# A change to a kernel

A Trainium2 kernel in raw Bass. Each change is traced through the code before it is run; then its result is given, and at the end why.

## The inputs

From the reference program:

~~~python
kernel_name = 'mk_conv_preact_d1_conv_nchw384_r2_1af4f1'
_drawn_inputs = setup_inputs
def setup_inputs(seed: int=0):
    np.random.seed(seed)
    _w = jnp.asarray
    def _rec_inputs():
        import jax
        import jax.numpy as jnp
        _gk = jax.random.key(seed)
        x = -0.0003483 + 1 * jax.random.normal(jax.random.fold_in(_gk, 1), (16, 192, 48, 48), jnp.float32)
        return x
    x = _rec_inputs()
    def _L0_conv_setup():
        import jax, jax.numpy as jnp
        import numpy as np
        EPS = 1e-12
        key = jax.random.key(seed)
        k1, k2, k3 = jax.random.split(key, 3)
        b, c, H, W = (16, 192, 48, 48)
        heads = 8
        x = jax.random.normal(k1, (b, c, H, W), dtype=jnp.float32)
        w_qkv = jax.random.normal(k2, (c, 3 * c), dtype=jnp.float32) / np.sqrt(c)
        temperature = jnp.ones((1, heads, 1, 1), dtype=jnp.float32)
        w_out = jax.random.normal(k3, (c, c), dtype=jnp.float32) / np.sqrt(c)
        b_out = jnp.zeros((c,), dtype=jnp.float32)
        return {'x': x, 'w_qkv': w_qkv, 'temperature': temperature, 'w_out': w_out, 'b_out': b_out}
    _L0_conv_all = _L0_conv_setup()
    _L0_conv_in = {k: v for k, v in _L0_conv_all.items() if k in ('w_qkv', 'temperature', 'w_out', 'b_out')}
    del _L0_conv_all
    return {'x': x, 'L0_conv_w_qkv': _L0_conv_in['w_qkv'], 'L0_conv_temperature': _L0_conv_in['temperature'], 'L0_conv_w_out': _L0_conv_in['w_out'], 'L0_conv_b_out': _L0_conv_in['b_out']}
def setup_inputs(seed=0):
    import zlib
    import numpy as np
    out = dict(_drawn_inputs(seed))
    spreads = {'L0_conv_temperature': (1.0, 0.2), 'L0_conv_b_out': (0.0, 0.1)}
    factors = {}
    for name, (base, spread) in spreads.items():
        noise = np.random.default_rng([zlib.crc32(name.encode()), seed]).standard_normal(out[name].shape)
        drawn = base * np.exp(spread * noise) if base else spread * noise
        out[name] = jnp.asarray(drawn.astype(out[name].dtype))
    for name, factor in factors.items():
        out[name] = (out[name] * factor).astype(out[name].dtype)
    return out
~~~

## The kernel

This version passes the check below. Parts that the changes do not touch are left out, as marked.

~~~python
from contextlib import ExitStack
import numpy as np
import concourse.bass as bass
from concourse import mybir
ALU = mybir.AluOpType
ACT = mybir.ActivationFunctionType
F32 = mybir.dt.float32
F16 = mybir.dt.float16
BF16 = mybir.dt.bfloat16
AX_X = mybir.AxisListType.X
P = 128
HEADS = 8
CG = 6
GN_EPS = 1e-5
NORM_EPS = 1e-12
NX = 3
TOK_RING = 4
RING = 4
LOAD_LAG = 2
AHEAD = 3
XN_RING = 3
GN_COL = 400
X_SCALE = 1 / 8
M_SCALE = 8.0
W_SCALE = 16.0
A_SCALE = 16.0
NORM_FACTOR = W_SCALE * X_SCALE ** 2
LOGIT_FACTOR = NORM_FACTOR / (W_SCALE ** 2 * X_SCALE ** 2)
M_EVAC = M_SCALE / (W_SCALE ** 2 * A_SCALE)
G_C, G_HL, G_B = 192, 256, 448
PE_A = {0: ["flip"], 8: ["v"], 11: ["m"]}
PE_B = {0: ["gram"], 1: ["sums"], "in 4": ["w0"], "in 7": ["w1"], 11: ["scores"], 13: ["squares"]}
ACT_A = {0: ["h6"], 1: ["h7"], 3: ["x8"], 4: ["h8"], 6: ["exp"], 11: ["v"], 14: ["m"]}
ACT_B = ["x0", "x1", "x2", "h0", "h1", "t2", "t0", "t1", "h2", "x3", "h3", "p", "x4", "h4", "x5", "h5", "x6", "x7"]
POOL_B = ["power", 0, 1, 2, 3, 4, "norms", 5, 6, 7, 8]
VEC_A = {0: ["soft_in"], 3: ["soft_out"], 7: ["v"], 11: ["m0"], 13: ["m1"], 17: ["stats"]}
VEC_B = {0: ["gram"], 1: ["var"], 3: ["z"], 5: ["t2"], 7: ["t0", "t1"], 10: ["lo"], 13: ["norms"], 17: ["spread", "bn", "bn", "bn", "bn"]}
FIRST_PE_A = {17: ["sums"]}
FIRST_PE_B = {0: ["gram"], 2: ["w0"], 7: ["w1", "scores", "squares"]}
FIRST_ACT_A = {1: [6, 7], 2: [9], 3: [10], 4: [12], 5: [13], 6: [14]}
FIRST_ACT_B = ["h0", "h1", "x2", "h2", "t2", "t0", "t1", "x3", "p", "h3", "x4", "h4", "x5"]
FIRST_POOL_B = ["power", 0, 1, 2, 3, "norms", 4, 5, 6, 7, 8]
FIRST_VEC_A = {17: ["bn"] * 7 + ["stats"]}
FIRST_VEC_B = {0: ["var", "gram", "wm", "v0", "v1", "z", "t2", "t0"],
               1: ["t1", "lo", "bn", "norms", "wo", "spread", "bn", "bn", "bn"]}
FIRST_BN = (0, 2, 2, 2, 1)
BN_A = {1: 2, 5: 4, 9: 6, 11: 2}
BN_EARLY = 4
POOL_SECONDS = (3, 5)
BY_VECTOR_1 = 2
SECOND_PE_A = {3: ["flip"], 10: ["v"], 13: ["m"]}
SECOND_ACT_A = {0: ["h5"], 1: ["x6"], 2: ["h6"], 3: ["x7"], 4: ["h7"], 5: ["x8"], 6: ["exp"], 7: ["h8"], 12: ["v"], 15: ["m"]}
LAST_PE_A = {0: ["m"]}
LAST_PE_B = {0: ["gram"], 2: ["w0"], 3: ["w1"], 6: ["scores"], 7: ["squares"], 11: ["flip"], 16: ["v"]}
LAST_ACT_A = {0: ["m"]}
LAST_ACT_B = ["t2", "t0", "t1", "p", "exp", "v"]
LAST_POOL_B = ["norms"]
LAST_VEC_A = {0: ["m0", "m1"]}
LAST_VEC_B = {0: ["gram"], 2: ["z"], 3: ["t2", "t0", "t1"], 4: ["lo"], 6: ["norms"], 9: ["spread"], 11: ["soft_in"], 13: ["soft_out"], 15: ["v"]}
SUMS_AT = next(n for n, what in PE_B.items() if "sums" in what)
def preact_attention(nc, x, w_qkv, temperature, w_out, b_out, ident, ident16, groups, headmask, out):
    B, C, H, W = x.shape
    N = H * W
    D = C // HEADS
    C1 = C - P
    PAIRS = B // 2
    SLOTS = N // P
    HC = C // 2
    NH = HEADS // 2
    GROUPS = 3
    GW = N // GROUPS
    BW = GW // 2
    TILE = 3 * N
    ROWS = [(t, g) for g in range(GROUPS) for t in ((1, 0, 2) if g == 1 else (0, 2, 1))]
    OUTS = [(t, g * GW + k * BW) for t, g in ROWS for k in (0, 1)]
    NO = len(OUTS)
    CHUNKS = [(t, g) for g in range(GROUPS) for t in (0, 2, 1)]
    NC_ = len(CHUNKS)
    NB = N // BW
    MINIS = [(t, s) for s in range(NB) for t in (0, 2, 1)]
    FIRST = [(t, g) for t in (1, 0, 2) for g in range(GROUPS)]
    WHOLE = 12
    HIGH_BY_VECTOR = (8, 11)
    BY_POOL = [k for k, (t, s) in enumerate(MINIS) if t == 0 or (t == 2 and s in POOL_SECONDS)]
    BY_VECTOR = [k for k in range(len(MINIS)) if k not in BY_POOL]
# ... lines 86 to 89 left out
    with ExitStack() as ctx:
        def sb(name, shape, dt=F32):
            return ctx.enter_context(nc.sbuf_tensor(name, shape, dt))
        def sem(name):
            return ctx.enter_context(nc.semaphore(name))
# ... lines 95 to 98 left out
        xn = sb("xn", [P, XN_RING, GW])
        tok = sb("tok", [P, TOK_RING, 2, 384], F16)
        w0 = sb("w0", [P, 3 * C])
        w1 = sb("w1", [P, 3 * C])
# ... lines 103 to 136 left out
        pw16 = sb("pw16", [P, 3, 2, 2 * C + P - HC], F16)
# ... lines 138 to 148 left out
        mh0 = sb("mh0", [P, 2, C], F16)
# ... lines 150 to 152 left out
        g_ps = ctx.enter_context(nc.psum_tensor("g_ps", [P, 2, 512], F32))
        s_ps = ctx.enter_context(nc.psum_tensor("s_ps", [P, 2, 512], F32))
        u_ps = ctx.enter_context(nc.psum_tensor("u_ps", [P, RING, 512], F32))
        z_ps = s_ps[:, 1, 0:C].bitcast(F16)
        def slot_ps(j):
            return u_ps[:, j % RING, 0:384].bitcast(F16)
        def slot_words(j):
            return u_ps[:, j % RING, 0:384]
        def block_ps(n):
            return u_ps[:, (SLOTS + n) % RING, 0:BW]
        qk_ps = s_ps[0:HC, 1, 0:2 * C].rearrange("p (b j c) -> p b j c", b=2, j=2)
        def t_ps(k):
            return g_ps[:, k, 0:2 * C] if k < 2 else s_ps[:, 0, 0:2 * C]
        n_ps = s_ps[:, 0, 5 * HC:5 * HC + 8]
        lz = s_ps[0:HC, 0, 4 * HC:5 * HC].rearrange("p (a d) -> p a d", a=4)
        ez = s_ps[0:HC, 1, 4 * HC:5 * HC].rearrange("p (a d) -> p a d", a=4)
        am = s_ps[0:HC, 1, 0:4 * HC].rearrange("p (a g d) -> p a g d", a=4, g=NH)
        def sums_ps(first):
            return s_ps[:, 1, GN_COL:GN_COL + 18] if first else u_ps[:, (SLOTS + SUMS_AT + 3) % RING, GN_COL:GN_COL + 18]
        c_group = sem("c_group")
        c_small = sem("c_small")
        c_in = sem("c_in")
        fills = sem("fills")
# ... lines 176 to 207 left out
        gl_ok = sem("gl_ok")
        z_mm = sem("z_mm")
        z_ok = sem("z_ok")
        t_mm = sem("t_mm")
        th_ok = sem("th_ok")
        tl_ok = sem("tl_ok")
        s_mm = sem("s_mm")
        r8_ok = sem("r8_ok")
        pw_ok = sem("pw_ok")
        ph_ok = sem("ph_ok")
        pl_ok = sem("pl_ok")
# ... lines 219 to 230 left out
        vl_ok = sem("vl_ok")
        m_mm = sem("m_mm")
        mh_ok = sem("mh_ok")
# ... lines 234 to 236 left out
        STAT, GVAR, NORM, SOFT, ATTN = 6, 4, 2, 5, 6
        def high_count(k):
            if k < WHOLE:
                return k + 1 - sum(n <= k for n in HIGH_BY_VECTOR)
            return WHOLE - len(HIGH_BY_VECTOR) + (k - WHOLE) % 3 + 1
        T_AT = (2, 3, 1)
        def need(eng, s, value):
            if not isinstance(value, int) or value > 0:
                eng.wait_ge(s, value)
        class Chain:
            def __init__(self, eng, s, base, length):
                self.eng, self.s, self.base, self.length, self.n = eng, s, base, length, 0
            def then(self, ins):
                ins.then_inc(self.s, 1)
                self.n += 1
                assert self.n <= self.length
                if self.n < self.length:
                    self.eng.wait_ge(self.s, self.base + self.n)
        def xcol(q, t, c, n):
            return x_sb[:, bass.ds((q % NX) * TILE + t * N + c, n)]
        def for_pairs(eng, step):
            for p in range(-1, PAIRS):
                step(p)
        def hooks(p, first, usual, last, last_step, second=None):
            if p == 0 and second:
                return second
            return first if p < 0 else last if p == last_step else usual
        block = ctx.enter_context(nc.Block())
        @block.sync
        def _(sp):
            def fixed(v):
                return v if isinstance(v, int) else sp.snap(v)
            def places(q):
                return [[fixed((q % NX) * TILE + t * N + g * GW) for t in range(3)] for g in range(GROUPS)]
            def images(q):
                return [fixed(2 * q + b) for b in (0, 1)]
            def ends(at, image, dram, t, c, n):
                rows = [(slice(0, P), slice(0, P), t // 2)] if t != 1 else \
                    [(slice(C1 * b, C1 * b + C1), slice(P, C), b) for b in (0, 1)]
                return [(x_sb[part, bass.ds(at[t], n)],
                         dram[bass.ds(image[b], 1), chan, c:c + n].rearrange("o c n -> (o c) n")) for part, chan, b in rows]
            def load(at, image, par, t, g):
                for chip, dram in ends(at[g], image, x_d, t, g * GW, GW):
                    sp.dma_start(chip, dram).then_inc(x_in[t][g][par], 16)
            def load_lower(g):
                chip, dram = ends(places(0)[g], images(0), x_d, 1, g * GW, GW)[0]
                sp.dma_start(chip, dram).then_inc(x_in[1][g][0], 16)
            def copy_parts(par, g):
                cols = slice(g * GW, g * GW + GW)
                for b in (0, 1):
                    for i, part in enumerate((h_sb, l_sb)):
                        sp.dma_start(hl[C1 * i:C1 * i + C1, b, cols], part[C1 * b:C1 * b + C1, par, 1, cols]
                                     ).then_inc(hl_in[g], 16)
            def step(p, par, more):
                at, image, done = places(p), images(p), [fixed((p + 1) * NO + 2 * k + 2) for k in range(NC_)]
                image_in = images(p + NX)
                halves = [fixed(p * NC_ + 3 * g + 3) for g in range(GROUPS)]
                landed = [fixed((p + 1) * (32 if t == 1 else 16)) for t, g in ROWS]
                for k in range(NC_ + LOAD_LAG):
                    if k < NC_:
                        t, g = ROWS[k]
                        sp.wait_ge(out_ok, done[k])
                        for chip, dram in ends(at[g], image, o_d, t, g * GW, GW):
                            sp.dma_start(dram, chip).then_inc(stored[t][g], 16)
                    if more and k >= LOAD_LAG:
                        t, g = ROWS[k - LOAD_LAG]
                        sp.wait_ge(stored[t][g], landed[k - LOAD_LAG])
                        load(at, image_in, 1 - par, t, g)
                    done_group = {2: 0, 5: 1, NC_ + LOAD_LAG - 1: 2}.get(k)
                    if done_group is not None and p + 1 < PAIRS:
                        sp.wait_ge(l_ok, halves[done_group])
                        copy_parts(1 - par, done_group)
            for q in range(NX):
# ... lines 310 to 313 left out
                if q == 1:
                    sp.dma_start(w0[:, :], w_qkv[0:P, :]).then_inc(c_in, 16)
                    sp.dma_start(w1[0:C1, :], w_qkv[P:C, :]).then_inc(c_in, 16)
                    sp.dma_start(w1[C1:P, :], w_qkv[P:C, :]).then_inc(c_in, 16)
                    sp.dma_start(wo[:, :, :], w_out.rearrange("(j p) c -> p j c", j=2)).then_inc(c_in, 16)
                if q == 2:
# ... lines 320 to 338 left out
            for t, g in ROWS:
                sp.wait_ge(stored[t][g], PAIRS * (32 if t == 1 else 16))
        @block.gpsimd
        def _(pool):
            def first_split():
                pool.wait_ge(norm, NORM)
                for n, k in enumerate(BY_POOL):
                    t, part = MINIS[k]
                    cols, at = slice(part * BW, part * BW + BW), xn[:, n % XN_RING, 0:BW]
                    nc.gpsimd.tensor_scalar(at, xcol(0, t, part * BW, BW), rb[:, 0, 0, t:t + 1], rb[:, 0, 1, t:t + 1],
                                            ALU.mult, ALU.add).then_inc(xn0_pool, 1)
                    pool.wait_ge(xn0_pool, n + 1)
                    pool.wait_ge(h0_ok, high_count(k))
                    nc.gpsimd.tensor_tensor(l_sb[:, 0, t, cols], at, h_sb[:, 0, t, cols], ALU.subtract).then_inc(l0_pool, 1)
            def lows(terms, base, length):
                ch = Chain(pool, low_ok, base, length)
                for dst, src, hi, at in terms:
                    ch.then(nc.gpsimd.tensor_scalar(at, src, W_SCALE, None, ALU.mult))
                    ch.then(nc.gpsimd.tensor_tensor(dst, at, hi, ALU.subtract))
            def low_constants():
                pool.wait_ge(high_ok, 1)
                qk, upper = slice(0, 2 * C), slice(0, C1)
                lows(((wl0[:, :], w0[:, qk], wh0[:, :], xn[:, 0, 0:2 * C]),
                      (wl1[upper, :], w1[upper, qk], wh1[upper, :], xn[upper, 1, 0:2 * C])), 0, 4)
                pool.wait_ge(low_ok, 4)
                pool.wait_ge(c_small, 16 * (4 + NH))
                for b in (0, 1):
                    nc.gpsimd.tensor_scalar(temp4[:, 2 * b:2 * b + 2], tmp2[:, :], LOGIT_FACTOR, None, ALU.mult
                                            ).then_inc(temp_ok, 1)
                    pool.wait_ge(temp_ok, 1 + b)
            def split(q, par, cs):
                for c in cs:
# ... lines 371 to 377 left out
                    nc.gpsimd.tensor_tensor(l_sb[:, par, t, cols], xn[:, c % XN_RING, :], h_sb[:, par, t, cols],
                                            ALU.subtract).then_inc(l_ok, 1)
            def group_power(q, par):
                pool.wait_ge(var_ok, q + 1)
                nc.gpsimd.tensor_tensor(grs[:, :], gvar[:, :], minus_half[:, :].to_broadcast([P, 3]), ALU.pow
                                        ).then_inc(grs_ok, 1)
                pool.wait_ge(grs_ok, q + 1)
                need(pool, h_ok, (q - 2) * NC_)
                ch = Chain(pool, norm, q * NORM, NORM)
                ch.then(nc.gpsimd.tensor_scalar(rb[:, par, 0, :], grs[:, :], X_SCALE, None, ALU.mult))
                ch.then(nc.gpsimd.tensor_tensor(rb[:, par, 1, :], nmean[:, :], rb[:, par, 0, :], ALU.mult))
            def norm_power(q):
                pool.wait_ge(diag, q + 1)
                nc.gpsimd.tensor_tensor(r8[:, :], n8[:, :], minus_half[0:HC, :].to_broadcast([HC, 8]), ALU.pow
                                        ).then_inc(r8_ok, 1)
                pool.wait_ge(r8_ok, q + 1)
                pool.wait_ge(temp_ok, 2)
                nc.gpsimd.tensor_tensor(rk[:, :], r8[:, 0:4], temp4[:, :], ALU.mult).then_inc(rk_ok, 1)
            def step(p, par=None, half=None):
                first = isinstance(p, int) and p < 0
                par = p % 2 if isinstance(p, int) else par
                if first:
                    group_power(0, 0)
                    first_split()
                    low_constants()
                more, norm_next = (not isinstance(p, int) or p + k < PAIRS for k in (1, 2))
                for what in hooks(p, FIRST_POOL_B, POOL_B, LAST_POOL_B, PAIRS - 2):
                    if isinstance(what, int):
                        if norm_next:
                            split(p + 2, par, [what])
                    elif what == "power":
                        if norm_next:
                            group_power(p + 2, par)
                    elif more:
                        norm_power(p + 1)
# ... lines 413 to 415 left out
        def _(act):
# ... lines 417 to 419 left out
            def chunk_value(q, par, c):
                t, g = CHUNKS[c]
                if c == 0:
                    act.wait_ge(norm, (q + 1) * NORM)
                if q == 1 and c < XN_RING:
                    act.wait_ge(low_ok, 4)
                need(act, l_ok, (q - 1) * NC_ + c + 1 - XN_RING)
                nc.scalar.activation(xn[:, c % XN_RING, :], xcol(q, t, g * GW, GW), ACT.Identity,
                                     bias=rb[:, par, 1, t:t + 1], scale=rb[:, par, 0, t:t + 1]).then_inc(xn_ok, 1)
            def chunk_high(q, par, c):
                t, g = CHUNKS[c]
                if q == 1 and c == 0:
                    act.wait_ge(norm, 2 * NORM)
                nc.scalar.activation(h_sb[:, par, t, g * GW:g * GW + GW], xcol(q, t, g * GW, GW), ACT.Identity,
                                     bias=rb[:, par, 1, t:t + 1], scale=rb[:, par, 0, t:t + 1]).then_inc(h_ok, 1)
            def first_high(k):
                t, part = MINIS[k]
                cols = slice(part * BW, part * BW + (BW if k < WHOLE else GW))
                nc.scalar.activation(h_sb[:, 0, t, cols], xcol(0, t, cols.start, cols.stop - cols.start), ACT.Identity,
                                     bias=rb[:, 0, 1, t:t + 1], scale=rb[:, 0, 0, t:t + 1]).then_inc(h0_ok, 1)
            def high_constants():
# ... lines 441 to 448 left out
                nc.scalar.mul(woh[:, :, 0:C], wo[:, :, :], W_SCALE)
                nc.scalar.mul(woh[:, :, C:C + P], wo[:, :, 0:P], W_SCALE).then_inc(high_ok, 1)
            def split(q, par, what):
                t, g = CHUNKS[int(str(what)[-1])]
                if str(what)[0] != "x" and t == 0:
                    need(act, out_mm, (q - 2) * NO + (g + 1) * NO // GROUPS)
                if not isinstance(what, str) or what[0] == "x":
                    chunk_value(q, par, int(str(what)[-1]))
                if not isinstance(what, str) or what[0] == "h":
                    chunk_high(q, par, int(str(what)[-1]))
            def to_tok(q, j):
                act.wait_ge(tr_mm, q * SLOTS + j + 1)
                need(act, gram_mm, q * SLOTS + j + 1 - TOK_RING)
                nc.scalar.copy(tok[:, j % TOK_RING, :, :].rearrange("p b n -> p (b n)").bitcast(F32), slot_words(j)
                               ).then_inc(tok_a, 1)
            def exp(q):
                act.wait_ge(soft, (q + 1) * SOFT)
                nc.scalar.activation(ez[:, :, :], lz[:, :, :], ACT.Exp).then_inc(exp_ok, 1)
            def high_v(q):
                for b in (0, 1):
                    act.wait_ge(v_mm, 2 * q + b + 1)
                    nc.scalar.copy(vh[:, b, :], s_ps[0:HC, b, 0:2 * C]).then_inc(vh_ok, 1)
            def high_m(q):
                act.wait_ge(m_mm, 2 * q + 1)
                nc.scalar.mul(mh0[:, :, :].rearrange("p b c -> p (b c)"), s_ps[:, 0, 0:2 * C], M_EVAC).then_inc(mh_ok, 1)
                act.wait_ge(m_mm, 2 * q + 2)
                for b in (0, 1):
                    r = slice(C1 * b, C1 * b + C1)
                    ins = nc.scalar.mul(mh1[r, b, :], s_ps[r, 1, 0:C], M_EVAC)
                ins.then_inc(mh_ok, 1)
                act.wait_ge(mh_ok, 3 * q + 2)
                for b in (0, 1):
                    ins = nc.scalar.copy(mh1[C1 * (1 - b):C1 * (1 - b) + C1, b, :], mh1[C1 * b:C1 * b + C1, b, :])
                ins.then_inc(mh_ok, 1)
            def small_gram(q):
                act.wait_ge(gram_mm, (q + 1) * SLOTS)
                for b in (0, 1):
                    nc.scalar.copy(e16[:, b, :], g_ps[:, b, G_C:512]).then_inc(e_ok, 1)
            def high_gram(q):
                for b in (0, 1):
                    act.wait_ge(gfull, 2 * q + b + 1)
                    nc.scalar.copy(q16[:, b, 0, :], g_ps[:, b, 0:256]).then_inc(gh_ok, 1)
            def high_t(q, k):
                src = g_ps[:, k, :] if k < 2 else s_ps[:, 0, :]
                act.wait_ge(t_mm, 3 * q + T_AT[k])
                nc.scalar.copy(tq[:, k, 0, :], src[:, 0:C]).then_inc(th_ok, 1)
            def high_products(q):
                need(act, n_mm, q)
                for k in (2, 0, 1):
                    act.wait_ge(pw_ok, 3 * q + T_AT[k])
                    nc.scalar.copy(pw16[:, k, 0, 0:2 * C], t_ps(k)).then_inc(ph_ok, 1)
            small_steps = {"p": high_products, "t0": lambda q: high_t(q, 0), "t1": lambda q: high_t(q, 1), "t2": lambda q: high_t(q, 2),
                           "exp": exp, "v": high_v, "m": high_m}
            def of_chunk(what):
                return isinstance(what, int) or what[0] in "xh"
            def step(p, par=None, half=None):
                first = isinstance(p, int) and p < 0
                loop = not isinstance(p, int)
                par = p % 2 if not loop else par
                gram, small, norm_next = loop or p + 1 < PAIRS, not first, loop or p + 2 < PAIRS
                if first:
                    high_constants()
                    act.wait_ge(norm, NORM)
                    for k in range(6):
                        first_high(k)
                for j in range(SLOTS):
                    if gram:
                        to_tok(p + 1, j)
                    for what in hooks(p, FIRST_ACT_A, ACT_A, LAST_ACT_A, PAIRS - 1, SECOND_ACT_A).get(j, ()):
                        if first:
                            first_high(what)
                        elif of_chunk(what):
                            if gram:
                                split(p + 1, 1 - par, what)
                        elif small:
                            small_steps[what](p)
                if gram:
                    small_gram(p + 1)
                    high_gram(p + 1)
                for what in hooks(p, FIRST_ACT_B, ACT_B, LAST_ACT_B, PAIRS - 2):
                    if of_chunk(what):
                        if norm_next:
                            split(p + 2, par, what)
                    elif gram:
                        small_steps[what](p + 1)
            for_pairs(act, step)
        @block.vector
        def _(dve):
            V = nc.vector
# ... lines 538 to 549 left out
            def copy_bias():
                dve.wait_ge(c_small, 16 * (4 + NH))
                V.tensor_copy(bias[:, 2:3], bias[:, 0:1])
            def out_weights():
                dve.wait_ge(high_ok, 1)
                for cols, n in ((slice(0, C), C), (slice(C, C + P), P)):
                    V.scalar_tensor_tensor(out=wol[:, :, cols], in0=wo[:, :, 0:n], scalar=W_SCALE, in1=woh[:, :, cols],
                                           op0=ALU.mult, op1=ALU.subtract).then_inc(wo_ok, 1)
            def mixed_weights():
                dve.wait_ge(high_ok, 1)
                for b in (0, 1):
                    r = slice(C1 * b, C1 * b + C1)
                    V.scalar_tensor_tensor(out=wml[r, b, :], in0=w1[r, qk], scalar=W_SCALE, in1=wmh[r, b, :],
                                           op0=ALU.mult, op1=ALU.subtract).then_inc(wm_ok, 1)
            def value_weights():
                dve.wait_ge(wv_tr, 1)
                wv_ps = u_ps[0:HC, RING - 1, 0:2 * C].rearrange("p (j c) -> p j c", j=2)
                V.tensor_scalar(wvh[:, :, :], wv_ps, W_SCALE, None, ALU.mult).then_inc(wv_ok, 1)
                dve.wait_ge(wv_ok, 1)
                V.scalar_tensor_tensor(out=wvl[:, :, :], in0=wv_ps, scalar=W_SCALE, in1=wvh[:, :, :],
                                       op0=ALU.mult, op1=ALU.subtract).then_inc(wv_ok, 1)
            def first_value(i):
                t, part = MINIS[BY_VECTOR[i]]
                need(dve, l0_vec, i - 1)
                V.tensor_scalar(s_ps[:, i % 2, 0:BW], xcol(0, t, part * BW, BW), rb[:, 0, 0, t:t + 1], rb[:, 0, 1, t:t + 1],
                                ALU.mult, ALU.add).then_inc(xn0_vec, 1)
# ... lines 576 to 586 left out
            def second_value(c):
                t, g = CHUNKS[c]
                if c == 0:
                    dve.wait_ge(norm, 2 * NORM)
                    dve.wait_ge(low_ok, 4)
                V.tensor_scalar(xn[:, c, :], xcol(1, t, g * GW, GW), rb[:, 1, 0, t:t + 1], rb[:, 1, 1, t:t + 1],
                                ALU.mult, ALU.add).then_inc(xn1_vec, 1)
            def piece(q, k, last=None):
                (t, g), i = CHUNKS[k // 2], k % 2
                if i == 0:
                    dve.wait_ge(x_in[t][g][q % 2], (q // 2 + 1) * (32 if t == 1 else 16))
                part = 2 * g + i
                ins = V.bn_stats(bnst[:, t, 6 * part:6 * part + 6], xcol(q, t, part * BW, BW))
                if last is None and k % NB == NB - 1 or last:
                    ins.then_inc(bn_done, 1)
# ... lines 602 to 614 left out
            def group_variance(q, first):
# ... lines 616 to 625 left out
                V.tensor_scalar(gvar[:, :], gvar[:, :], GN_EPS, GN_EPS, ALU.add, ALU.max).then_inc(var_ok, 1)
            def norms(q):
                dve.wait_ge(n_mm, q + 1)
                V.tensor_scalar(n8[:, :], n_ps[0:HC, :], NORM_EPS ** 2 * NORM_FACTOR, None, ALU.max).then_inc(diag, 1)
            def spread(q):
                dve.wait_ge(r8_ok, q + 1)
                dve.wait_ge(s_mm, q + 1)
                V.tensor_tensor(qk_s[:, :, :].rearrange("p (b j) c -> p b j c", b=2), qk_ps,
                                r8[:, 4:8].rearrange("p (b j) -> p b j", b=2).unsqueeze(3).to_broadcast([HC, 2, 2, HC]),
                                ALU.mult).then_inc(qk_ok, 1)
            def softmax_in(q):
                dve.wait_ge(flip_mm, q + 1)
                dve.wait_ge(rk_ok, q + 1)
# ... lines 639 to 659 left out
            def low_v(q):
                for b in (0, 1):
                    dve.wait_ge(vh_ok, 2 * q + b + 1)
                    V.tensor_tensor(vl[:, b, :], s_ps[0:HC, b, 0:2 * C], vh[:, b, :], ALU.subtract).then_inc(vl_ok, 1)
            def lowm(dst, src, hi):
                return V.scalar_tensor_tensor(out=dst, in0=src, scalar=M_EVAC, in1=hi, op0=ALU.mult, op1=ALU.subtract)
            def low_m0(q):
                dve.wait_ge(mh_ok, 3 * q + 1)
                lowm(ml0[:, :, :].rearrange("p b c -> p (b c)"), s_ps[:, 0, 0:2 * C],
                     mh0[:, :, :].rearrange("p b c -> p (b c)")).then_inc(ml_ok, 1)
            def low_m1(q):
                dve.wait_ge(mh_ok, 3 * q + 2)
                l1 = ml1[:, :, :].rearrange("p t c -> p (t c)")
                lowm(l1[0:C1, 0:C], s_ps[0:C1, 1, 0:C], mh1[0:C1, 0, :])
                lowm(l1[C1:P, C:2 * C], s_ps[C1:P, 1, 0:C], mh1[C1:P, 1, :]).then_inc(ml_ok, 1)
            def low_gram(q):
                for b in (0, 1):
                    dve.wait_ge(gh_ok, 2 * q + b + 1)
                    V.tensor_tensor(q16[:, b, 1, :], g_ps[:, b, 0:256], q16[:, b, 0, :], ALU.subtract
                                    ).then_inc(gl_ok, 1)
            def z_copy(q):
                dve.wait_ge(z_mm, q + 1)
                V.tensor_copy(z16[:, :, :].rearrange("p b c -> p (b c)"), z_ps).then_inc(z_ok, 1)
            def low_t(q, k):
                src = g_ps[:, k, :] if k < 2 else s_ps[:, 0, :]
                dve.wait_ge(th_ok, 3 * q + T_AT[k])
                V.tensor_tensor(tq[:, k, 1, :], src[:, 0:C], tq[:, k, 0, :], ALU.subtract).then_inc(tl_ok, 1)
                dve.wait_ge(tl_ok, 3 * q + T_AT[k])
                V.scalar_tensor_tensor(out=src[:, 0:2 * C], in0=src[:, 0:2 * C], scalar=W_SCALE, in1=(w1 if k == 2 else w0)[:, 0:2 * C],
                                       op0=ALU.mult, op1=ALU.mult).then_inc(pw_ok, 1)
            def low_products(q):
                for k in (2, 0, 1):
                    dve.wait_ge(ph_ok, 3 * q + T_AT[k])
                    V.tensor_tensor(pw16[:, k, 1, 0:2 * C], t_ps(k), pw16[:, k, 0, 0:2 * C], ALU.subtract).then_inc(pl_ok, 1)
            def result(q, n):
                (t, c), w = OUTS[n], BW
                dve.wait_ge(out_mm, q * NO + n + 1)
                xs = xcol(q, t, c, w)
                V.scalar_tensor_tensor(out=xs, in0=block_ps(n), scalar=bias[:, t:t + 1], in1=xs,
                                       op0=ALU.add, op1=ALU.add).then_inc(out_ok, 1)
            small_steps = {"gram": low_gram, "z": z_copy, "t0": lambda q: low_t(q, 0), "t1": lambda q: low_t(q, 1),
                           "t2": lambda q: low_t(q, 2), "lo": low_products, "norms": norms, "spread": spread, "soft_in": softmax_in,
                           "soft_out": softmax_out, "v": low_v, "m0": low_m0, "m1": low_m1}
            def step(p):
                first, gram, small, norm_next = p < 0, p + 1 < PAIRS, p >= 0, p + 2 < PAIRS
                now = [(p + 2, k) for k in range(0 if first else BN_EARLY, 3 * NB)] if norm_next else []
                later = [(p + 3, k) for k in range(BN_EARLY)] if p + 3 < PAIRS else []
                def pieces(todo, count):
                    for _ in range(count if todo else 0):
                        piece(*todo.pop(0))
                def norm_step(what):
                    if what == "var":
                        group_variance(p + 2, first)
                    else:
                        channel_stats(p + 2)
                if first:
                    order = [CHUNKS.index(chunk) * 2 + i for chunk in FIRST for i in (0, 1)]
                    for n, k in enumerate(order):
                        piece(0, k, n % NB == NB - 1)
                    channel_stats(0)
                    group_variance(0, True)
                    value_weights()
                    pieces(now, 4)
                    dve.wait_ge(norm, NORM)
                    for i in range(0, len(BY_VECTOR), 2):
                        first_value(i)
                        first_value(i + 1)
                        pieces(now, FIRST_BN[i // 2])
                        first_low(i)
                        first_low(i + 1)
                    copy_bias()
                for j in range(SLOTS):
                    for what in hooks(p, FIRST_VEC_A, VEC_A, LAST_VEC_A, PAIRS - 1).get(j, ()):
                        if what == "stats":
                            if norm_next:
                                norm_step(what)
                        elif what == "bn":
                            pieces(now, 1)
                        elif small:
                            small_steps[what](p)
                    pieces(now, 0 if first else BN_A.get(j, 0))
                assert not now
                for n in range(NO):
                    if small:
                        result(p, n)
                    for what in hooks(p, FIRST_VEC_B, VEC_B, LAST_VEC_B, PAIRS - 2).get(n, ()):
                        if what == "var":
                            if norm_next:
                                norm_step(what)
                        elif what == "bn":
                            pieces(later, 1)
                        elif what == "wo":
                            out_weights()
                        elif what == "wm":
                            mixed_weights()
                        elif what in ("v0", "v1"):
                            second_value(int(what[1]))
                        elif gram:
                            small_steps[what](p + 1)
                assert not later
            for_pairs(dve, step)
        @block.tensor
        def _(pe):
            def mm(dst, lhs, rhs, start, stop=False):
                return nc.tensor.matmul(dst, lhs, rhs, start=start, stop=stop, skip_group_check=True)
            def transpose_wv():
                pe.wait_ge(c_in, 64)
                for j in (0, 1):
                    cols = slice(2 * C + HC * j, 2 * C + HC * j + HC)
                    nc.tensor.transpose(u_ps[0:HC, RING - 1, C * j:C * j + P], w0[:, cols], id32[:, :])
                    last = nc.tensor.transpose(u_ps[0:HC, RING - 1, C * j + P:C * j + C], w1[0:C1, cols], id32[0:C1, 0:C1])
                last.then_inc(wv_tr, 1)
            def group_sums(q, first):
                pe.wait_ge(stat, (q + 1) * STAT)
                if not first:
                    pe.wait_ge(out_ok, (q - 1) * NO + SUMS_AT)
                dst_ps = sums_ps(first)
                for dst, srcs in ((0, ((0, 0), (1, 4))), (1, ((1, 1), (0, 2), (2, 3))), (2, ((2, 0), (1, 5)))):
                    for k, (src, g) in enumerate(srcs):
                        last = mm(dst_ps[:, 6 * dst:6 * dst + 6], grp[:, g, :],
                                  parts[:, :, src, :], k == 0, k == len(srcs) - 1)
                last.then_inc(gn_mm, 1)
            def in_tok(q, j):
                pe.wait_ge(tok_a, q * SLOTS + j + 1)
            def transposes(q, par, j):
# ... lines 785 to 804 left out
                nc.tensor.transpose(bank[:, :, P + C1:P + 2 * C1], l_sb[:, par, 1, px], id16[:, :]).then_inc(tr_mm, 1)
            def gram(q, j):
                in_tok(q, j)
                if j == 0:
# ... lines 809 to 818 left out
            def finish_gram(q):
                def wide(bank, e, end):
                    mm(bank[:, 0:P], e[:, 128:256], id16[:, :], False)
                    mm(bank[:, 0:P], id16[:, :], e[:, 128:256], False)
                    mm(bank[:, P:C], id16[:, :], e[:, 64:128], False)
                    return mm(bank[:, P:C], id16[:, :], e[:, 256:320], False, end)
                def corner(bank, e, end):
                    mm(bank[0:C1, G_C:G_C + C1], e[C1:P, 0:C1], id16[C1:P, C1:P], False)
                    return mm(bank[0:C1, G_C:G_C + C1], id16[C1:P, C1:P], e[C1:P, 0:C1], False, end)
                for b, parts_ in ((0, (wide, corner)), (1, (corner, wide))):
                    pe.wait_ge(e_ok, 2 * q + b + 1)
                    parts_[0](g_ps[:, b, :], e16[:, b, :], False)
                    parts_[1](g_ps[:, b, :], e16[:, b, :], True).then_inc(gfull, 1)
            def gram_weights(q, ready):
                z = z16
                if q == 0:
                    if not ready:
                        pe.wait_ge(high_ok, 1)
                    pe.wait_ge(low_ok, 4 if ready else 2)
                if not ready:
                    pe.wait_ge(gl_ok, 2 * q + 2)
                else:
                    pe.wait_ge(z_ok, q + 1)
                def whole_rows():
                    for b in (0, 1):
                        dst = g_ps[:, b, 0:2 * C]
                        hi, lo = (q16[:, b, i, 0:P] for i in (0, 1))
                        if not ready:
                            mm(dst, hi, wh0[:, :], True)
                            mm(dst, hi, wl0[:, :], False)
                            mm(dst, lo, wh0[:, :], False)
                        else:
                            mm(dst, z[:, b, 0:P], wh1[:, :], False)
                            mm(dst, z[:, b, 0:P], wl1[:, :], False, True).then_inc(t_mm, 1)
                def shared_rows():
                    if not ready:
                        need(pe, ml_ok, 2 * q)
                    for k in (range(3, 5) if ready else range(3)):
                        for b in (0, 1):
                            dst = s_ps[C1 * b:C1 * b + C1, 0, 0:2 * C]
                            hi, lo = (q16[:, b, i, P:C] for i in (0, 1))
                            lhs, rhs = ((hi, wh0), (hi, wl0), (lo, wh0), (z[:, b, P:C], wh1), (z[:, b, P:C], wl1))[k]
                            last = mm(dst, lhs, rhs[:, :], k == 0, k == 4)
                    if ready:
                        last.then_inc(t_mm, 1)
                if ready:
                    shared_rows()
# ... lines 866 to 876 left out
                last.then_inc(z_mm, 1)
            def scores(q):
                pe.wait_ge(tl_ok, 3 * q + 3)
                if q == 0:
                    pe.wait_ge(wm_ok, 2)
# ... lines 882 to 890 left out
                last.then_inc(s_mm, 1)
            def squares(q):
                pe.wait_ge(pl_ok, 3 * q + 3)
                for a in range(4):
                    c = C - C * (a // 2) + HC * (a % 2)
                    terms = [(pw16[:, k, i, c:c + P], side[:, k, :]) for k in range(3) for i in (0, 1)]
                    dst = n_ps.rearrange("p (s b j) -> p s j b", s=2, b=2)[:, a // 2, a % 2, :]
                    for k, (lhs, one) in enumerate(terms):
                        last = mm(dst, lhs, one, k == 0, k == len(terms) - 1)
                last.then_inc(n_mm, 1)
            def flip(q):
                pe.wait_ge(qk_ok, q + 1)
                for a in range(4):
                    last = nc.tensor.transpose(s_ps[0:HC, 0, HC * a:HC * a + HC], qk_s[:, a, :], id32[0:HC, 0:HC])
                last.then_inc(flip_mm, 1)
            def attn_values(q):
                pe.wait_ge(attn, (q + 1) * ATTN)
                for b in (0, 1):
                    for j in (0, 1):
                        a_hi, a_lo = (ax[:, i, 2 * b + j, :, :].rearrange("p g d -> p (g d)") for i in (0, 1))
                        dst = s_ps[0:HC, b, C * j:C * j + C]
                        mm(dst, a_hi, wvh[:, j, :], True)
                        mm(dst, a_hi, wvl[:, j, :], False)
                        last = mm(dst, a_lo, wvh[:, j, :], False, True)
                    last.then_inc(v_mm, 1)
            def folded_weights(q):
                pe.wait_ge(vl_ok, 2 * q + 2)
                if q == 0:
                    pe.wait_ge(wo_ok, 2)
                for b in (0, 1):
                    for j in (0, 1):
                        c0 = C * j
                        dst = s_ps[:, 0, C * b:C * b + C]
                        mm(dst, vh[:, b, c0:c0 + P], woh[:, j, 0:C], j == 0)
                        mm(dst, vh[:, b, c0:c0 + P], wol[:, j, 0:C], False)
                        last = mm(dst, vl[:, b, c0:c0 + P], woh[:, j, 0:C], False, j == 1)
                last.then_inc(m_mm, 1)
                for j in (0, 1):
                    for k in range(3):
                        for b in (0, 1):
                            v, wo = ((vh, woh), (vh, wol), (vl, woh))[k]
                            last = mm(s_ps[C1 * b:C1 * b + C1, 1, 0:C], v[:, b, C * j + P:C * j + C],
                                      wo[:, j, P * b:P * b + C], j == 0 and k == 0, j == 1 and k == 2)
                last.then_inc(m_mm, 1)
            def result(q, par, n, sums, between):
                (t, c), w = OUTS[n], BW
                h, l = (a[:, par, :, :] for a in (h_sb, l_sb))
                def bank_free(n):
                    if n >= RING:
                        pe.wait_ge(out_ok, (q + 1) * NO + n - RING + 1)
                    elif isinstance(q, int) and q == PAIRS - 1:
                        pe.wait_ge(out_ok, q * NO + NO - RING + (n + SLOTS) % RING + 1)
                def lower_weights(n, start):
                    at = OUTS[n][1]
                    return mm(block_ps(n), ml1[:, 1, :], h[:, 1, at:at + w], start, not start)
                def two_halves(start):
                    dst = block_ps(n)
                    for b in (0, 1):
                        mm(dst[C1 * b:C1 * b + C1, :], mh1[:, b, P - P * b:C - P * b], hl[:, b, c:c + w], start)
                    for k, (m, a) in enumerate(((mh0, h), (mh0, l), (ml0, h))):
                        for b in (0, 1):
                            last = mm(dst[C1 * b:C1 * b + C1, :], m[:, b, P:C], a[:, 2 * b, c:c + w], False,
                                      k == 2 and not start)
                    return last
                if n == 0:
                    pe.wait_ge(ml_ok, 2 * q + 2)
                    pe.wait_ge(mh_ok, 3 * q + 3)
                if n != 5:
                    bank_free(n)
                if n % (NO // GROUPS) == 0:
                    pe.wait_ge(hl_in[n // (NO // GROUPS)], (q + 1) * 64)
                if t != 1:
                    b, dst, x = t // 2, block_ps(n), slice(c, c + w)
                    mm(dst, mh0[:, b, 0:P], h[:, t, x], True)
                    mm(dst, mh0[:, b, 0:P], l[:, t, x], False)
                    mm(dst, mh1[:, b, C1 * b:C1 * b + P], hl[:, b, x], False)
                    mm(dst, ml0[:, b, 0:P], h[:, t, x], False)
                    mm(dst, ml1[:, t, :], h[:, 1, x], False, True).then_inc(out_mm, 1)
                elif n in (4, 16):
                    if sums:
                        pe.wait_ge(gstep, (q + 2) * GVAR + 1)
                    lower_weights(n, True)
                    if n == 4:
                        bank_free(n + 1)
                        lower_weights(n + 1, True)
                    between()
                    two_halves(False).then_inc(out_mm, 1)
                elif n == 5:
                    two_halves(False).then_inc(out_mm, 1)
                elif n == 17:
                    two_halves(True)
                    lower_weights(n, False).then_inc(out_mm, 1)
                else:
                    two_halves(True)
                    if n == 7:
                        between()
                        for k in (6, 7):
                            lower_weights(k, False).then_inc(out_mm, 1)
            small_steps = {"gram": finish_gram, "w0": lambda q: gram_weights(q, False),
                           "w1": lambda q: gram_weights(q, True), "scores": scores, "squares": squares, "flip": flip,
                           "v": attn_values, "m": folded_weights}
            def step(p, par=None, half=None):
                first = isinstance(p, int) and p < 0
                loop = not isinstance(p, int)
                par = p % 2 if not loop else par
                if first:
                    pe.wait_ge(c_group, 48)
                    group_sums(0, True)
                    transpose_wv()
                more, small, norm_next = loop or p + 1 < PAIRS, not first, loop or p + 2 < PAIRS
                if more:
                    for j in range(AHEAD):
                        transposes(p + 1, 1 - par, j)
                for j in range(SLOTS):
                    if more:
                        gram(p + 1, j)
                        if j + AHEAD < SLOTS:
                            transposes(p + 1, 1 - par, j + AHEAD)
                    for what in hooks(p, FIRST_PE_A, PE_A, LAST_PE_A, PAIRS - 1, SECOND_PE_A).get(j, ()):
                        if what == "sums":
                            if norm_next:
                                group_sums(p + 2, first)
                        elif small:
                            small_steps[what](p)
                if first:
                    pe.wait_ge(fills, 1)
                table = hooks(p, FIRST_PE_B, PE_B, LAST_PE_B, PAIRS - 2)
                def steps_at(place):
                    for what in table.get(place, ()):
                        if what == "sums":
                            if norm_next:
                                group_sums(p + 2, first)
                        elif more:
                            small_steps[what](p + 1)
                for n in range(NO):
                    if small:
                        result(p, par, n, norm_next and n == SUMS_AT + 3, lambda: steps_at(f"in {n}"))
                    steps_at(n)
            for_pairs(pe, step)
def constants():
    C, C1 = 192, 64
# ... lines 1032 to 1034 left out
    for n, (src, dst) in enumerate(((0, 0), (1, 1), (0, 1), (2, 1), (1, 0), (1, 2))):
# ... lines 1036 to 1041 left out
_INS = ['x', 'L0_conv_w_qkv', 'L0_conv_temperature', 'L0_conv_w_out', 'L0_conv_b_out']
_OUTS = [((16, 192, 48, 48), 'float32')]
def kernel(**inputs):
# ... lines 1045 to 1052 left out
    for name, a in given.items():
        arrays[f"in_{name}_dram"] = a
        args.append(nc.dram_tensor(f"in_{name}_dram", a.shape, _mybir.dt.from_np(a.dtype), kind="ExternalInput").ap())
    for i, (shape, dtype) in enumerate(_OUTS):
        dt = _mybir.dt.from_np(_np.dtype(dtype))
        args.append(nc.dram_tensor(f"out_{i}_dram", shape, dt, kind="ExternalOutput").ap())
# ... lines 1059 to 1063 left out
~~~

## The check

Each version is built for the chip and then run in the instruction-level simulator with its race detector on. The run must end, and the outputs must be finite and agree with the reference within bounds. A version can fail by a data race, a semaphore race, a deadlock, NaN or inf, wrong values, a read of memory that it has not written, or a refusal by the build. The simulator fills memory that was never written with NaN and refuses most reads of bytes that still belong to an earlier tile. The race detector takes semaphore waits and drains, with what follows from them, as order. Queue order serves between TensorE's matmuls and transposes, except in the row-tile case below; on another engine it does not order a compute instruction's write after an earlier compute instruction's read, whatever the distance. It also counts as data races, when nothing orders them, two engines on one PSUM bank and 32-partition quadrant, reads included; two matmuls from different row tiles of one tiling mode into one bank and quadrant; and two Pool instructions in which different Q7 cores both read or both write the same 16 partitions, the cores being counted from each operand's start partition. A wait on an engine's compute instruction covers its earlier compute instructions. Most reads of SBUF or PSUM bytes last written under another tensor's name are refused, padding included.

## Change 1, to the kernel above

~~~diff
--- before.py
+++ after.py
@@ -51,12 +51,12 @@
 SECOND_PE_A = {3: ["flip"], 10: ["v"], 13: ["m"]}
 SECOND_ACT_A = {0: ["h5"], 1: ["x6"], 2: ["h6"], 3: ["x7"], 4: ["h7"], 5: ["x8"], 6: ["exp"], 7: ["h8"], 12: ["v"], 15: ["m"]}
 LAST_PE_A = {0: ["m"]}
-LAST_PE_B = {0: ["gram"], 2: ["w0"], 3: ["w1"], 6: ["scores"], 7: ["squares"], 11: ["flip"], 16: ["v"]}
+LAST_PE_B = {0: ["gram"], 1: ["w0"], 2: ["w1"], 6: ["squares"], 7: ["scores"], 9: ["flip"], 15: ["v"]}
 LAST_ACT_A = {0: ["m"]}
-LAST_ACT_B = ["t2", "t0", "t1", "p", "exp", "v"]
+LAST_ACT_B = ["t2", "p", "t0", "t1", "exp", "v"]
 LAST_POOL_B = ["norms"]
 LAST_VEC_A = {0: ["m0", "m1"]}
-LAST_VEC_B = {0: ["gram"], 2: ["z"], 3: ["t2", "t0", "t1"], 4: ["lo"], 6: ["norms"], 9: ["spread"], 11: ["soft_in"], 13: ["soft_out"], 15: ["v"]}
+LAST_VEC_B = {0: ["gram"], 1: ["z"], 2: ["y2", "y0", "y1", "l2", "lo"], 3: ["l0", "l1", "norms"], 6: ["spread"], 9: ["soft_in"], 11: ["soft_out"], 14: ["v"]}
 SUMS_AT = next(n for n, what in PE_B.items() if "sums" in what)
 def preact_attention(nc, x, w_qkv, temperature, w_out, b_out, ident, ident16, groups, headmask, out):
     B, C, H, W = x.shape
@@ -163,6 +163,8 @@
         qk_ps = s_ps[0:HC, 1, 0:2 * C].rearrange("p (b j c) -> p b j c", b=2, j=2)
         def t_ps(k):
             return g_ps[:, k, 0:2 * C] if k < 2 else s_ps[:, 0, 0:2 * C]
+        def products(q, k):
+            return xn[:, k, 0:2 * C] if q == PAIRS - 1 else t_ps(k)
         n_ps = s_ps[:, 0, 5 * HC:5 * HC + 8]
         lz = s_ps[0:HC, 0, 4 * HC:5 * HC].rearrange("p (a d) -> p a d", a=4)
         ez = s_ps[0:HC, 1, 4 * HC:5 * HC].rearrange("p (a d) -> p a d", a=4)
@@ -496,7 +498,7 @@
                 need(act, n_mm, q)
                 for k in (2, 0, 1):
                     act.wait_ge(pw_ok, 3 * q + T_AT[k])
-                    nc.scalar.copy(pw16[:, k, 0, 0:2 * C], t_ps(k)).then_inc(ph_ok, 1)
+                    nc.scalar.copy(pw16[:, k, 0, 0:2 * C], products(q, k)).then_inc(ph_ok, 1)
             small_steps = {"p": high_products, "t0": lambda q: high_t(q, 0), "t1": lambda q: high_t(q, 1), "t2": lambda q: high_t(q, 2),
                            "exp": exp, "v": high_v, "m": high_m}
             def of_chunk(what):
@@ -684,13 +686,17 @@
                 src = g_ps[:, k, :] if k < 2 else s_ps[:, 0, :]
                 dve.wait_ge(th_ok, 3 * q + T_AT[k])
                 V.tensor_tensor(tq[:, k, 1, :], src[:, 0:C], tq[:, k, 0, :], ALU.subtract).then_inc(tl_ok, 1)
-                dve.wait_ge(tl_ok, 3 * q + T_AT[k])
-                V.scalar_tensor_tensor(out=src[:, 0:2 * C], in0=src[:, 0:2 * C], scalar=W_SCALE, in1=(w1 if k == 2 else w0)[:, 0:2 * C],
+                if q < PAIRS - 1:
+                    dve.wait_ge(tl_ok, 3 * q + T_AT[k])
+                    weighted_t(q, k)
+            def weighted_t(q, k):
+                dve.wait_ge(t_mm, 3 * q + T_AT[k])
+                V.scalar_tensor_tensor(out=products(q, k), in0=t_ps(k), scalar=W_SCALE, in1=(w1 if k == 2 else w0)[:, 0:2 * C],
                                        op0=ALU.mult, op1=ALU.mult).then_inc(pw_ok, 1)
             def low_products(q):
                 for k in (2, 0, 1):
                     dve.wait_ge(ph_ok, 3 * q + T_AT[k])
-                    V.tensor_tensor(pw16[:, k, 1, 0:2 * C], t_ps(k), pw16[:, k, 0, 0:2 * C], ALU.subtract).then_inc(pl_ok, 1)
+                    V.tensor_tensor(pw16[:, k, 1, 0:2 * C], products(q, k), pw16[:, k, 0, 0:2 * C], ALU.subtract).then_inc(pl_ok, 1)
             def result(q, n):
                 (t, c), w = OUTS[n], BW
                 dve.wait_ge(out_mm, q * NO + n + 1)
@@ -698,7 +704,9 @@
                 V.scalar_tensor_tensor(out=xs, in0=block_ps(n), scalar=bias[:, t:t + 1], in1=xs,
                                        op0=ALU.add, op1=ALU.add).then_inc(out_ok, 1)
             small_steps = {"gram": low_gram, "z": z_copy, "t0": lambda q: low_t(q, 0), "t1": lambda q: low_t(q, 1),
-                           "t2": lambda q: low_t(q, 2), "lo": low_products, "norms": norms, "spread": spread, "soft_in": softmax_in,
+                           "t2": lambda q: low_t(q, 2), "l0": lambda q: low_t(q, 0), "l1": lambda q: low_t(q, 1),
+                           "l2": lambda q: low_t(q, 2), "y0": lambda q: weighted_t(q, 0), "y1": lambda q: weighted_t(q, 1),
+                           "y2": lambda q: weighted_t(q, 2), "lo": low_products, "norms": norms, "spread": spread, "soft_in": softmax_in,
                            "soft_out": softmax_out, "v": low_v, "m0": low_m0, "m1": low_m1}
             def step(p):
                 first, gram, small, norm_next = p < 0, p + 1 < PAIRS, p >= 0, p + 2 < PAIRS
@@ -835,15 +843,14 @@
                     if not ready:
                         pe.wait_ge(high_ok, 1)
                     pe.wait_ge(low_ok, 4 if ready else 2)
-                if not ready:
-                    pe.wait_ge(gl_ok, 2 * q + 2)
-                else:
+                if ready:
                     pe.wait_ge(z_ok, q + 1)
                 def whole_rows():
                     for b in (0, 1):
                         dst = g_ps[:, b, 0:2 * C]
                         hi, lo = (q16[:, b, i, 0:P] for i in (0, 1))
                         if not ready:
+                            pe.wait_ge(gl_ok, 2 * q + b + 1)
                             mm(dst, hi, wh0[:, :], True)
                             mm(dst, hi, wl0[:, :], False)
                             mm(dst, lo, wh0[:, :], False)
@@ -914,10 +921,10 @@
                         last = mm(dst, a_lo, wvh[:, j, :], False, True)
                     last.then_inc(v_mm, 1)
             def folded_weights(q):
-                pe.wait_ge(vl_ok, 2 * q + 2)
                 if q == 0:
                     pe.wait_ge(wo_ok, 2)
                 for b in (0, 1):
+                    pe.wait_ge(vl_ok, 2 * q + b + 1)
                     for j in (0, 1):
                         c0 = C * j
                         dst = s_ps[:, 0, C * b:C * b + C]
@@ -952,17 +959,28 @@
                             last = mm(dst[C1 * b:C1 * b + C1, :], m[:, b, P:C], a[:, 2 * b, c:c + w], False,
                                       k == 2 and not start)
                     return last
+                def high_rows(n):
+                    t, c = OUTS[n]
+                    x = slice(c, c + w)
+                    mm(block_ps(n), mh0[:, t // 2, 0:P], h[:, t, x], True)
+                    mm(block_ps(n), mh0[:, t // 2, 0:P], l[:, t, x], False)
+                in_front = RING if q == PAIRS - 1 else 0
                 if n == 0:
+                    if in_front:
+                        pe.wait_ge(mh_ok, 3 * q + 1)
+                    for k in range(in_front):
+                        bank_free(k)
+                        high_rows(k)
+                    pe.wait_ge(mh_ok, 3 * q + 3)
                     pe.wait_ge(ml_ok, 2 * q + 2)
-                    pe.wait_ge(mh_ok, 3 * q + 3)
-                if n != 5:
+                if n != 5 and n >= in_front:
                     bank_free(n)
                 if n % (NO // GROUPS) == 0:
                     pe.wait_ge(hl_in[n // (NO // GROUPS)], (q + 1) * 64)
                 if t != 1:
                     b, dst, x = t // 2, block_ps(n), slice(c, c + w)
-                    mm(dst, mh0[:, b, 0:P], h[:, t, x], True)
-                    mm(dst, mh0[:, b, 0:P], l[:, t, x], False)
+                    if n >= in_front:
+                        high_rows(n)
                     mm(dst, mh1[:, b, C1 * b:C1 * b + P], hl[:, b, x], False)
                     mm(dst, ml0[:, b, 0:P], h[:, t, x], False)
                     mm(dst, ml1[:, t, :], h[:, 1, x], False, True).then_inc(out_mm, 1)
~~~

### Trace

1. The hunks in order.
 - `LAST_PE_B`: w0, w1, flip and v move earlier, and squares goes before scores.
 - `LAST_ACT_B`: "p" moves in front of t0 and t1.
 - `LAST_VEC_B`: new entries y2, y0, y1, l2, l0, l1.
 - `products(q, k)`: `xn[:, k, 0:384]` for q = 7, otherwise the PSUM view.
 - `high_products` and `low_products` read through `products`.
 - `low_t` is split, and `weighted_t` waits on `t_mm` and increments `pw_ok`.
 - `gram_weights`: the `gl_ok` wait goes into the b loop.
 - `folded_weights`: the `vl_ok` wait goes into the b loop.
 - PE `result`: for q = 7, four blocks get `high_rows` in front, in the `u_ps` banks.

2. When the new tables act. `hooks(p, ..., PAIRS - 2)` picks the LAST_*_B tables at p = 6, and the steps run with q = 7. `products` then gives xn with shape [128, 384], inside GW = 768. The counts for q = 7 are T_AT = (2, 3, 1), so k = 2 waits for 22, k = 0 for 23 and k = 1 for 24.

3. Does the split disturb q < 7? `low_t` still waits on `th_ok`, subtracts, waits on `tl_ok`, then calls `weighted_t`. The extra `t_mm` wait is already met through `th_ok`. In-place PSUM output remains as before, so nothing moves there.

4. Does the PE-DVE schedule at p = 6 stall?
 - PE issues w0 after block 1, and DVE runs z after result 1. PE w1 after block 2 waits `z_ok`, which is satisfied.
 - DVE `norms` sits after result 3 and needs squares, after PE block 6. Block 6 needs `out_ok` for result 2 and block 7 for result 3, both ahead of norms. Squares needs `pl_ok` 24, from lo at n = 2.
 - `spread` after result 6 needs scores at PE block 7, which needs result 3. Block 6 completes in the n = 7 branch, before scores.
 - Flip at 9 needs result 5 and spread. soft_out after result 11 precedes PE v at 15, whose block needs result 11. DVE v after result 14 needs only that.
 No cycle shows.

5. Does ACT close a cycle? Its list is t2, p, t0, t1, exp, v. p waits `pw_ok` 22, 23, 24, given by y2, y0, y1. DVE l2 waits `th_ok` 22, given by t2. lo waits `ph_ok`, given by p, and l0 and l1 wait for t0 and t1, issued after p. All advance.

6. Who orders the reads of T? For k = 0 and 1, ACT's t0 and t1 read `g_ps` only after p has waited `pw_ok` 24, so y0 and y1 are complete. DVE l0 and l1 then wait on `th_ok` 23 and 24. These banks are taken in turn.

7. And k = 2? ACT's first entry is t2: `act.wait_ge(t_mm, 3 * q + T_AT[k])` is `t_mm >= 22`, then a copy from `src[:, 0:C]` with src = `s_ps[:, 0, :]`. DVE's y2 has `dve.wait_ge(t_mm, 3 * q + T_AT[k])`, also 22, then reads `t_ps(2)`, which is `s_ps[:, 0, 0:384]`. Both cover partitions 0-127 of the same bank. Could something put one before the other?
 - y2 does not wait on `th_ok`; the first such wait on DVE is l2, three entries later.
 - ACT's wait on `pw_ok` is in p, issued after t2. ACT's preceding work is the gram copies, finished before `gl_ok`, and gives no edge from y2.
 - DVE's preceding waits are `z_mm` and `out_mm` for results 1 and 2, none of which follow from t2.
 - PE raises `t_mm` to 22 once, in `shared_rows`, releasing both engines together.
 The old text had DVE wait on `th_ok` first. So an ACT read and a DVE read of bank 0 of `s_ps` stand unordered. The Trainium skill's PSUM page says that two different engines on one bank and quadrant collide, ScalarE read with VectorE read included. The check counts reads as well.

8. The xn writes. Earlier users are Pool splits of pair 7 (reads) and ACT chunk values. The last split's subtract is counted in `l_ok`, and the grams of pair 7 need all l_sb columns. The transpose waits are in left-out lines, so this is left there. The data in xn are written by y2, y0, y1 before p reads, by `pw_ok`; DVE's lo follows through `ph_ok`. Dtype is fp32 in SBUF, legal for both engines.

9. Squares before scores. Squares writes `n_ps` in bank 0 after `pl_ok` 24. l2 stands before lo on DVE, and its `th_ok` wait covers t2, so bank 0 is free. Scores writes bank 1 after `tl_ok` 24. z lay in bank 1 and was read before `z_ok`. Clean.

10. `gram_weights`: for b = 0, `gl_ok` 2q+1 shows that DVE has finished g_ps bank 0 and that both halves of q16[0] exist; for b = 1, the next count. The order of the calls when not ready is left out.

11. `folded_weights`: b = 0 overwrites s_ps bank 0 after `vl_ok` 2q+1, when `vl[0]` was taken from that bank. Bank 1 is first written after the b = 1 wait. Clean.

12. `high_rows` at q = 7: blocks 0-3 have t = 0, 0, 2, 2, and use mh0, ready by `mh_ok` 22. `bank_free(k)` is called before each, and blocks 18..21 mod 4 take banks 2, 3, 0, 1, all distinct. Later matmuls of each block use start False. Block 4 waits on result 0. Nothing is lost there.

13. Weighing. One fault stands: ACT's t2 copy and DVE's y2 on `s_ps` bank 0 at q = 7, released by the same count with no edge between them. It holds on every schedule, since no wait relates them. Values would be finite and no stall is foreseen, so the detector should report a PSUM bank race first.

Verdict before the run: it fails with a data race (chance of passing: 4 in 100).

### Result

The version failed with a data race.

~~~text
PsumBankConflict: PSUM bank conflict (core 0): Activation READ(s_ps) and the earlier DVE READ(s_ps) both use PSUM bank 2, partitions 0-31, and nothing orders them: the earlier instruction is DVE instruction #644 and engine Activation is only synchronized with DVE instructions through #642.
Prior Instruction I-2973 : DVE TensorScalarPtr wait:S[t_mm]>=22 out=[dt.float32@xn_set+1536:[[2304, 128], [1, 384]]] in=[dt.float32@s_ps_set:[[1024, 128], [1, 384]], 16, dt.float32@w1_set:[[576, 128], [1, 384]]] op0=AluOpType.mult reverse0=False op1=AluOpType.mult reverse1=False apply_transpose=False is_tensor_scalar_addr=False is_scalar_tensor_tensor=True is_tensor_tensor_scan=False negate_second_output=False  update:S[pw_ok]++1
Current Instruction I-1745 : ACT TensorCopy wait:S[t_mm]>=22 out=[dt.float16@tq_set+768:[[1152, 128], [1, 192]]] in=[dt.float32@s_ps_set:[[1024, 128], [1, 192]]]  update:S[th_ok]++1
~~~

## Trying a fix

Step 7 found this: PSUM bank 2 is bank 0 of `s_ps`; I-2973 is y2 and I-1745 is t2, both released by `t_mm` 22. A repair can supply an edge; placing t2 behind p supplies it through `pw_ok`, as already for t0 and t1.

~~~diff
--- before.py
+++ after.py
@@ -54,5 +54,5 @@
 LAST_PE_B = {0: ["gram"], 1: ["w0"], 2: ["w1"], 6: ["squares"], 7: ["scores"], 9: ["flip"], 15: ["v"]}
 LAST_ACT_A = {0: ["m"]}
-LAST_ACT_B = ["t2", "p", "t0", "t1", "exp", "v"]
+LAST_ACT_B = ["p", "t2", "t0", "t1", "exp", "v"]
 LAST_POOL_B = ["norms"]
 LAST_VEC_A = {0: ["m0", "m1"]}
~~~

p waits for `pw_ok` 22 to 24, so t2 reads bank 0 only after y2. l2 still waits for `th_ok` 22, whose numbering is unchanged, and y2, y0, y1 need only `t_mm`, so no cycle closes. Squares stays behind l2 through `pl_ok` 24. The remaining risk is a second fault past the stopping point, in the reordered scores or `high_rows`; the printed waits cover both. Chance of passing: 89 in 100.

The patched version passed the check.

The run confirms that ordering t2 after y2 closes the conflict and that no later fault stops this version (not run on a chip). It cures the fault, but t2 now also waits for y0, y1 and p's three copies, giving up the overlap of t2 with y0 and y1. A `th_ok` wait in `weighted_t` for k = 2 alone was another place. In the forecast, "the printed waits cover both" rested partly on left-out lines of `scores`.

## Why change 1 failed

The rule, that two engines on one bank and quadrant conflict, reads included, comes from the check, and the Trainium skill's PSUM page measures it: ScalarE read with VectorE read raised the error on 20 of 20 executes, with mostly wrong read data. A chip can report the collision and return wrong data when the two reads overlap in time. Before the change, DVE's `th_ok` wait in `low_t` preceded the weighted read.

The trace in hindsight. The forecast was right. Step 7 decided it, and step 6 is right that ACT reaches `g_ps` only after `pw_ok` 24, so k = 0 and 1 did not race. Step 8 rested on left-out transposes, step 10 on a left-out call order, and step 9 on a partly left-out `scores`. The patched version keeps the products in xn, squares before scores, the split `gl_ok` and `vl_ok` waits, and `high_rows`, so those doubts are settled for the simulator.

To carry over. When a change lets a second engine start on the producer's semaphore instead of the first reader's, check whether both then access one PSUM bank and quadrant, reads included, with no edge between them. When that edge is restored, check both queues for a wait on work queued behind it.
